# New processing order for the sorted node tiles, and a later step for writing the second group's sort records

A Trainium2 kernel in raw Bass, reviewed for correctness before it was run.

## The reference

~~~python
import numpy as np
import jax
import jax.numpy as jnp
def _softmax(x, axis=-1):
    return jax.nn.softmax(x, axis=axis)
def _gelu(x):
    return jax.nn.gelu(x, approximate=True)
def _silu(x):
    return jax.nn.silu(x)
def _sigmoid(x):
    return jax.nn.sigmoid(x)
def _layernorm(x, axis=-1, eps=1e-05):
    m = jnp.mean(x, axis=axis, keepdims=True)
    v = jnp.var(x, axis=axis, keepdims=True)
    return (x - m) / jnp.sqrt(v + eps)
def _scatter_add(tgt, idx, src, axis=0):
    return tgt.at[idx].add(src)
def _segment_sum(src, seg, n):
    return jax.ops.segment_sum(src, seg, n)
kernel_name = 'mk_adj_resnorm_d1_adj_r2_83be5f'
def setup_inputs(seed: int=0):
    np.random.seed(seed)
    _w = jnp.asarray
    def _rec_inputs():
        import jax
        import jax.numpy as jnp
        _gk = jax.random.key(seed)
        x = -0.0005207 + 1.001 * jax.random.normal(jax.random.fold_in(_gk, 1), (4096, 256), jnp.float32)
        _a = jax.random.bernoulli(jax.random.fold_in(_gk, 2), 0.000488281, (4096, 4096))
        _af = _a.astype(jnp.float32)
        adj = _af
        return (x, adj)
    x, adj = _rec_inputs()
    def _L0_gnn_setup():
        import jax, jax.numpy as jnp
        import numpy as np
        N = 2048
        INPUT_DIM = 256
        KEY_DIM = 64
        OUT_DIM = 256
        N_HEADS = 8
        def _xavier_normal(key, shape, gain):
            fan_in, fan_out = (shape[-2], shape[-1])
            std = gain * (2.0 / (fan_in + fan_out)) ** 0.5
            return jax.random.normal(key, shape, dtype=jnp.float32) * std
        key = jax.random.key(seed)
        kx, ka, kk, kq, kv, ko = jax.random.split(key, 6)
        gain = 2.0 ** 0.5
        node_matrix = jax.random.normal(kx, (N, INPUT_DIM), dtype=jnp.float32)
        adjacency_matrix = jax.random.randint(ka, (N, N), 0, 2).astype(jnp.float32)
        Wks = _xavier_normal(kk, (N_HEADS, INPUT_DIM, KEY_DIM), gain)
        Wqs = _xavier_normal(kq, (N_HEADS, INPUT_DIM, KEY_DIM), gain)
        Wvs = _xavier_normal(kv, (N_HEADS, INPUT_DIM, KEY_DIM), gain)
        Wo = _xavier_normal(ko, (N_HEADS, KEY_DIM, OUT_DIM), gain)
        return {'node_matrix': node_matrix, 'adjacency_matrix': adjacency_matrix, 'Wks': Wks, 'Wqs': Wqs, 'Wvs': Wvs, 'Wo': Wo}
    _L0_gnn_all = _L0_gnn_setup()
    _L0_gnn_in = {k: v for k, v in _L0_gnn_all.items() if k in ('Wks', 'Wqs', 'Wvs', 'Wo')}
    del _L0_gnn_all
    return {'x': x, 'adj': adj, 'L0_gnn_Wks': _L0_gnn_in['Wks'], 'L0_gnn_Wqs': _L0_gnn_in['Wqs'], 'L0_gnn_Wvs': _L0_gnn_in['Wvs'], 'L0_gnn_Wo': _L0_gnn_in['Wo']}
def reference(x, adj, L0_gnn_Wks, L0_gnn_Wqs, L0_gnn_Wvs, L0_gnn_Wo):
    import jax
    import jax.numpy as jnp
    def _L0_gnn_ref(node_matrix, adjacency_matrix, Wks, Wqs, Wvs, Wo):
        import jax, jax.numpy as jnp
        import numpy as np
        N = 2048
        INPUT_DIM = 256
        KEY_DIM = 64
        OUT_DIM = 256
        N_HEADS = 8
        def _xavier_normal(key, shape, gain):
            fan_in, fan_out = (shape[-2], shape[-1])
            std = gain * (2.0 / (fan_in + fan_out)) ** 0.5
            return jax.random.normal(key, shape, dtype=jnp.float32) * std
        n = adjacency_matrix.shape[0]
        adj = jnp.maximum(adjacency_matrix, jnp.eye(n, dtype=adjacency_matrix.dtype))
        keys = jnp.einsum('nj,hjk->hnk', node_matrix, Wks)
        queries = jnp.einsum('nj,hjk->hnk', node_matrix, Wqs)
        values = jnp.einsum('nj,hjk->hnk', node_matrix, Wvs)
        key_dim = Wks.shape[-1]
        atts = jnp.einsum('hqk,hmk->hqm', queries, keys) / key_dim ** 0.5
        atts = atts - 1e+16 * (1.0 - adj)[None, :, :]
        atts = jax.nn.softmax(atts, axis=-1)
        return jnp.einsum('hqm,hmk,hko->qo', atts, values, Wo)
    x = _layernorm(x + _L0_gnn_ref(x, adj, L0_gnn_Wks, L0_gnn_Wqs, L0_gnn_Wvs, L0_gnn_Wo), axis=-1)
    return x
_drawn_inputs = setup_inputs
def setup_inputs(seed=0):
    import zlib
    import numpy as np
    out = dict(_drawn_inputs(seed))
    spreads = {}
    factors = {}
    for name, (base, spread) in spreads.items():
        noise = np.random.default_rng([zlib.crc32(name.encode()), seed]).standard_normal(out[name].shape)
        drawn = base * np.exp(spread * noise) if base else spread * noise
        out[name] = jnp.asarray(drawn.astype(out[name].dtype))
    for name, factor in factors.items():
        out[name] = (out[name] * factor).astype(out[name].dtype)
    return out
~~~

## The kernel before

This version passed the check below.

Parts that the change does not touch are left out, as marked.

~~~python
import numpy as np
import concourse.bass as bass
from concourse import mybir
from contextlib import ExitStack
def graph_attention_resnorm_kernel(nc, x, adj, wks, wqs, wvs, wo, out):
    fp32 = mybir.dt.float32
    bf16 = mybir.dt.bfloat16
    i32 = mybir.dt.int32
    u32 = mybir.dt.uint32
    ALU = mybir.AluOpType
    ACT = mybir.ActivationFunctionType
    AX = mybir.AxisListType
    P = 128
    N, D = x.shape
    H, _, KD = wks.shape
    HK = H * KD
    T = N // P
    DC = D // P
    HC = HK // P
    EPS = 1e-5
    BIG = 1e16
    SCALE = float(KD) ** -0.5
    BANK = 512
    NB = N // BANK
    DIGITS = N // BANK
    KEY = BANK
    SEGS = 4
    SEG = BANK // SEGS
    LEVELS = 3
    BIAS = 127 * KEY
    NEAR = 16
    CAND = LEVELS * SEGS * 8
    GT = 16
    G = T // GT
    CAPS = [12, 5, 5, 4, 4, 4, 3, 3, 3, 3, 2, 2, 2, 2, 2, 1]
    LIMITS = [(0, 1, 12), (1, 3, 5), (3, 6, 4), (6, 10, 3), (10, 15, 2), (15, 16, 1)]
    ORDER = [15, 14, 13, 12, 11, 10, 9, 8, 7, 6, 0, 5, 4, 3, 2, 1] + [GT + i for i in (1, 2, 3, 4, 5, 6, 0, 7, 8, 9, 10, 11, 12, 13, 14, 15)]
    CAP = [CAPS[i % GT] for i in ORDER]
    SLOTS = 25
    def rooms():
        user = [-1] * SLOTS
        plan = []
        for t, c in enumerate(CAP):
            a = min(range(SLOTS - c + 1), key=lambda a: (max(user[a:a + c]), a))
            plan.append((a, max(user[a:a + c]) + 1))
            user[a:a + c] = [t] * c
        return plan
    ROOM = rooms()
    PIECE = 6
    TURNS, TILES, SCANS, BATCH = 4, 8, 6, 3
    EARLY = TURNS * SCANS + 1
    BATCHES = [(a, min(BATCH, T - a)) for a in range(0, T, BATCH)]
    STEPS = 4 + 4 * LEVELS + 1 + 3 * BATCH + 3
    NBAD = 2 * len(BATCHES) + G * len(LIMITS)
    RING = 8
    SIDES = 4
    RESULTS = 6
    X_AHEAD = 2
    LAG = 7
    SORT_AT = 8
    ORDER_AT = 9
    LISTS_AT = 11
    HALF = N // 2
    kv = nc.dram_tensor("kv_table", (N, 2 * HK), fp32, kind="Internal").ap()
    order = nc.dram_tensor("order_table", (N, 1 + NEAR), i32, kind="Internal").ap()
    ctx = ExitStack()
    with ctx:
        def sb(name, shape, dt=fp32):
            return ctx.enter_context(nc.sbuf_tensor(name, shape, dt))
        def sem(name):
            return ctx.enter_context(nc.semaphore(name))
        ident = sb("ident", [P, P])
        digit = sb("digit", [P, DIGITS, P], bf16)
        column = sb("column", [2, BANK], bf16)
        column_lo = sb("column_lo", [1, BANK], bf16)
        ones2 = sb("ones2", [2, P], bf16)
        ones = sb("ones", [P, P], bf16)
        before = sb("before", [P, P], bf16)
        ones_f = sb("ones_f", [P, NEAR * GT])
        degrees = sb("degrees", [P, NEAR, GT])
        nodes = sb("nodes", [P, T], i32)
        w = sb("w", [P, DC, 3 * HK])
        wo_sb = sb("wo_sb", [P, HC, D])
        eps = sb("eps", [P, 1])
        adj_sb = sb("adj_sb", [P, 2, 2, HALF])
        row = sb("row", [P, SIDES, 2 * HK + D])
        xT = sb("xT", [P, 2, DC, P])
        arena = sb("arena", [P, SLOTS, 2 * HK])
        keys = sb("keys", [P, BATCH, SEGS * 8], i32)
        col = sb("col", [P, BATCH, SEGS * 8], i32)
        bits = sb("bits", [P, BATCH, SEGS * 8], i32)
        val = sb("val", [P, LEVELS + 1, BATCH, SEGS * 8])
        expo = sb("expo", [P, BATCH, SEGS * 8], i32)
        power = sb("power", [P, BATCH, SEGS * 8], i32)
        cand = sb("cand", [P, BATCH, CAND])
        cand2 = sb("cand2", [P, BATCH, CAND])
        top = sb("top", [P, BATCH, NEAR])
        listed = sb("listed", [P, BATCH, NEAR])
        rec = sb("rec", [P, T, 1 + NEAR], i32)
        degree = sb("degree", [P, T])
        onehot = sb("onehot", [P, NEAR, GT], bf16)
        place = sb("place", [P, NEAR, GT])
        base = sb("base", [P, 1])
        rank = sb("rank", [P, T], i32)
        srt = sb("srt", [P, T, 1 + NEAR], i32)
        near = sb("near", [P, T, 1 + NEAR], i32)
        mask = sb("mask", [P, T, NEAR])
        crowd = sb("crowd", [P, 2 * len(BATCHES)])
        excess = sb("excess", [P, G * len(LIMITS)])
        bad = sb("bad", [P, NBAD])
        flag = sb("flag", [P, 1], i32)
        spent = row[:].rearrange("p b c -> p (b c)")
        prod = spent[:, 0:PIECE * HK].rearrange("p (a c) -> p a c", c=HK)
        xq = spent[:, PIECE * HK:PIECE * HK + RING * D].rearrange("p (u d) -> p u d", d=D)
        lg = sb("lg", [P, SIDES, CAPS[0], H])
        pr = sb("pr", [P, SIDES, CAPS[0], H])
        mx = sb("mx", [P, SIDES, H])
        sm = sb("sm", [P, SIDES, H])
        inv = sb("inv", [P, SIDES, H])
        o_sb = sb("o_sb", [P, HK])
        oT_sb = sb("oT_sb", [P, HC, P])
        joined_sb = sb("joined_sb", [P, RESULTS, D])
        st = sb("st", [P, SIDES, 6])
        mv4 = sb("mv4", [P, SIDES, 2])
        lnv = sb("lnv", [P, SIDES, 1])
        rs4 = sb("rs4", [P, SIDES, 1])
        less = sb("less", [P, SIDES, 1])
        shift = sb("shift", [P, SIDES, 1])
        logits = adj_sb[:, 0, :, :].rearrange("p h m -> p (h m)")
        kT = adj_sb[0:KD, 1, :, :].rearrange("p h m -> p (h m)")
        spare = arena[:].rearrange("p a c -> p (a c)")
        taken = [0]
        def carve(shape):
            n = int(np.prod(shape[1:]))
            v = spare[0:shape[0], taken[0]:taken[0] + n]
            taken[0] += n
            return v.rearrange("p (a c) -> p a c", c=shape[2]) if len(shape) == 3 else v
        vh = carve([P, T, KD])
        res = carve([P, T, D])
        woh = carve([KD, D])
        k_nat = carve([P, 4, KD])
        wqh = carve([P, DC, KD])
        x_nat = carve([P, D])
        x_natT = carve([P, DC, P])
        qT = carve([KD, P])
        pT = carve([P, 2, BANK])
        o_n = carve([P, KD])
        oT = carve([KD, P])
        nmax = sb("nmax", [P, 1])
        rsum = sb("rsum", [P, 1])
        rinv = sb("rinv", [P, 1])
        stats = sb("stats", [P, 6])
        mv = sb("mv", [P, 2])
        std = sb("std", [P, 1])
        rstd = sb("rstd", [P, 1])
        banks = [ctx.enter_context(nc.psum_tensor(f"bank{i}", [P, BANK], fp32)) for i in range(8)]
        PACK, XT, KV = 0, 2, 4
        XQ_PS, OT_PS, Q_PS, O_PS, Y_PS = 2, 3, 4, 6, 7
        w_in = sem("w_in")
        wq_in = sem("wq_in")
        column_ok = sem("column_ok")
        column_in = sem("column_in")
        adj_used = sem("adj_used")
        kv_copied = sem("kv_copied")
        order_out = sem("order_out")
        order_in = sem("order_in")
        wo_in = sem("wo_in")
        flag_ok = sem("flag_ok")
        sparse_done = sem("sparse_done")
        ident_zero = sem("ident_zero")
        ident_ok = sem("ident_ok")
        before_zero = sem("before_zero")
        sort_consts = sem("sort_consts")
        arena_zero = sem("arena_zero")
        rank_ok = sem("rank_ok")
        near_ok = sem("near_ok")
        joined = sem("joined")
        reusable = sem("reusable")
        pv_ps = sem("pv_ps")
        normed = sem("normed")
        digits_ok = sem("digits_ok")
        diag_ok = sem("diag_ok")
        keys_ok = sem("keys_ok")
        packed = sem("packed")
        xT_ps = sem("xT_ps")
        xT_ok = sem("xT_ok")
        kv_ps = sem("kv_ps")
        onehot_ok = sem("onehot_ok")
        place_ps = sem("place_ps")
        xqT_ps = sem("xqT_ps")
        shifted = sem("shifted")
        xqT_ok = sem("xqT_ok")
        q_ps = sem("q_ps")
        weighted = sem("weighted")
        o_copied = sem("o_copied")
        oT_ps = sem("oT_ps")
        oT_copied = sem("oT_copied")
        y_ps = sem("y_ps")
        bad_ok = sem("bad_ok")
        bad_ps = sem("bad_ps")
        eps_ok = sem("eps_ok")
        exps = sem("exps")
        moments = sem("moments")
        ln_ok = sem("ln_ok")
        rs_ok = sem("rs_ok")
        less_ok = sem("less_ok")
        shift_ok = sem("shift_ok")
        base_ok = sem("base_ok")
        decoded = sem("decoded")
        named = sem("named")
        placed = sem("placed")
        mask_ok = sem("mask_ok")
        excess_ok = sem("excess_ok")
        scores = sem("scores")
        products = sem("products")
        masked = sem("masked")
        maxima = sem("maxima")
        sums = sem("sums")
        inverses = sem("inverses")
        probs = sem("probs")
        half_moments = sem("half_moments")
        bad_part = sem("bad_part")
        x_in = [sem(f"x_in{i}") for i in range(4)]
        adj_in = [sem(f"adj_in{i}") for i in range(2)]
        rows_out = [sem(f"rows_out{i}") for i in range(4)]
        kv_in = [sem(f"kv_in{i}") for i in range(RING)]
        xq_in = [sem(f"xq_in{i}") for i in range(RING)]
        given = [sem(f"given{i}") for i in range(RESULTS)]
        passed_sp = sem("passed_sp")
        passed_pe = sem("passed_pe")
        passed_dve = sem("passed_dve")
        passed_pool = sem("passed_pool")
        g_xT_ok = sem("g_xT_ok")
        g_q_ps = sem("g_q_ps")
        g_res_in = sem("g_res_in")
        g_head_in = sem("g_head_in")
        g_k_in = sem("g_k_in")
        g_kT_ps = sem("g_kT_ps")
        g_kT_ok = sem("g_kT_ok")
        g_q_in = sem("g_q_in")
        g_adj_in = sem("g_adj_in")
        g_qT_ps = sem("g_qT_ps")
        g_qT_ok = sem("g_qT_ok")
        g_diag = sem("g_diag")
        g_bias = sem("g_bias")
        g_s_ps = sem("g_s_ps")
        g_logits = sem("g_logits")
        g_max = sem("g_max")
        g_exp = sem("g_exp")
        g_rinv = sem("g_rinv")
        g_pT_ps = sem("g_pT_ps")
        g_pT_ok = sem("g_pT_ok")
        g_pv = sem("g_pv")
        g_o = sem("g_o")
        g_oT_ps = sem("g_oT_ps")
        g_oT_ok = sem("g_oT_ok")
        g_head_done = sem("g_head_done")
        g_res = sem("g_res")
        g_stats = sem("g_stats")
        g_mv = sem("g_mv")
        g_std = sem("g_std")
# ... lines 262 to 268 left out
        kv_v = kv.rearrange("(t p) c -> t p c", p=P)
        order_g = order.rearrange("(g i p) c -> g p i c", i=GT, p=P)
        kv_h = kv.rearrange("(t p) (g k) -> p t g k", p=P, k=KD)
        kv_b = kv.rearrange("(b t p) (g k) -> b p t g k", p=P, t=4, k=KD)
# ... lines 273 to 284 left out
        def _(sp):
# ... lines 286 to 316 left out
            def read_order(g):
                sp.wait_ge(order_out, (g + 1) * (16 * GT))
                sp.dma_start(srt[:, g * GT:(g + 1) * GT, :], order_g[g, :, :, :]).then_inc(order_in, 16)
            def other_weights():
                for c in range(DC):
# ... lines 322 to 355 left out
        def _(pool):
# ... lines 357 to 365 left out
            nc.gpsimd.memset(ones[:], 1.0).then_inc(sort_consts, 1)
            nc.gpsimd.iota(degrees[:], [[-1, NEAR], [0, GT]], base=NEAR, channel_multiplier=0,
                           allow_small_or_imprecise_dtypes=True).then_inc(sort_consts, 1)
            nc.gpsimd.iota(nodes[:], [[P, T]], base=0, channel_multiplier=1).then_inc(sort_consts, 1)
# ... lines 370 to 374 left out
            def write_order(g):
                pool.wait_ge(rank_ok, g + 1)
                for i in range(g * GT, (g + 1) * GT):
                    nc.gpsimd.indirect_dma_start(order[:, :], bass.IndirectOffsetOnAxis(ap=rank[:, i:i + 1], axis=0),
                                                 rec[:, i, :], None).then_inc(order_out, 16)
# ... lines 380 to 382 left out
            def fetch_x(t):
                place = ORDER[t]
                pool.wait_ge(near_ok, t // GT + 1)
                if t >= RING:
                    pool.wait_ge(y_ps, t - RING + 1)
                nc.gpsimd.indirect_dma_start(xq[:, t % RING, :], None, x[:, :],
                                             bass.IndirectOffsetOnAxis(ap=near[:, place, 0:1], axis=0)).then_inc(xq_in[t % RING], 16)
            def fetch(t):
                place = ORDER[t]
                if ROOM[t][1]:
                    pool.wait_ge(pv_ps, ROOM[t][1])
# ... lines 394 to 397 left out
            def give(t):
                pool.wait_ge(normed, t + 1)
                nc.gpsimd.indirect_dma_start(out[:, :], bass.IndirectOffsetOnAxis(ap=near[:, ORDER[t], 0:1], axis=0),
                                             joined_sb[:, t % RESULTS, :], None).then_inc(given[t % RESULTS], 16)
            for t in range(X_AHEAD):
                fetch_x(t)
            for t in range(T + LAG):
                if t + X_AHEAD < T:
                    fetch_x(t + X_AHEAD)
                if t < T:
                    fetch(t)
                if t == ORDER_AT:
                    write_order(1)
                if t >= LAG:
# ... lines 412 to 416 left out
        def _(pe):
# ... lines 418 to 445 left out
            def places(g):
                flat = onehot[:].rearrange("p d t -> p (d t)")
                pe.wait_ge(onehot_ok, g + 1)
                nc.tensor.matmul(banks[PACK][:, 0:NEAR * GT], ones[:], flat, start=True, stop=True)
                nc.tensor.matmul(banks[PACK][:, NEAR * GT:2 * NEAR * GT], before[:], flat, start=True,
                                 stop=True).then_inc(place_ps, 1)
            def turn(i, first=False, last=False):
# ... lines 453 to 688 left out
        def _(dve):
# ... lines 690 to 753 left out
            def count_degrees(g):
                done = [(i + 1) * STEPS - 3 * (BATCH - size) for i, (a, size) in enumerate(BATCHES) if a < (g + 1) * GT]
                dve.wait_ge(decoded, done[-1])
                nc.vector.tensor_tensor(onehot[:], degree[:, g * GT:(g + 1) * GT].unsqueeze(1).to_broadcast([P, NEAR, GT]),
                                        degrees[:], ALU.is_equal).then_inc(onehot_ok, 1)
            def find_places(g):
                flat = place[:].rearrange("p d t -> p (d t)")
                n = NEAR * GT
                def settled(k):
                    dve.wait_ge(placed, g * 3 + k)
# ... lines 764 to 767 left out
                settled(1)
                nc.vector.tensor_scalar(base[:], base[:], float(GT * P), None, ALU.add).then_inc(base_ok, 1)
                nc.vector.tensor_tensor(flat, flat, banks[PACK][:, n:2 * n], ALU.add).then_inc(placed, 1)
                settled(2)
# ... lines 772 to 774 left out
                with nc.allow_low_precision(reason="whole numbers below N"):
                    nc.vector.tensor_reduce(rank[:, g * GT:(g + 1) * GT], place[:].rearrange("p d t -> p t d"), AX.X,
                                            ALU.add).then_inc(rank_ok, 1)
            def lists(g):
                ts = slice(g * GT, (g + 1) * GT)
                dve.wait_ge(order_in, g * 16 + 16)
                nc.vector.scalar_tensor_tensor(out=near[:, ts, :], in0=srt[:, ts, :], scalar=-1.0, in1=srt[:, ts, :],
                                               op0=ALU.mult, op1=ALU.max).then_inc(near_ok, 1)
                nc.vector.tensor_scalar(mask[:, ts, :], srt[:, ts, 1:], 0.0, -BIG, ALU.is_lt, ALU.mult).then_inc(mask_ok, 1)
                for n, (t0, t1, c) in enumerate(LIMITS):
                    k = g * len(LIMITS) + n
                    nc.vector.tensor_reduce(excess[:, k:k + 1], srt[:, g * GT + t0:g * GT + t1, 1 + c], AX.X,
                                            ALU.max).then_inc(excess_ok, 1)
            def scan(i, j, last=False):
# ... lines 789 to 823 left out
            def soften(t):
                if t < T:
                    s = t % SIDES
                    c = CAP[t]
                    l = lg[:, s, 0:c, :]
                    dve.wait_ge(mask_ok, t // GT + 1)
                    dve.wait_ge(scores, sum(-(-CAP[i] // PIECE) for i in range(t + 1)))
                    nc.vector.scalar_tensor_tensor(out=l, in0=l, scalar=SCALE,
                                                   in1=mask[:, ORDER[t], 0:c].unsqueeze(2).to_broadcast([P, c, H]),
                                                   op0=ALU.mult, op1=ALU.add).then_inc(masked, 1)
                if t:
# ... lines 835 to 939 left out
_INS = ['x', 'adj', 'L0_gnn_Wks', 'L0_gnn_Wqs', 'L0_gnn_Wvs', 'L0_gnn_Wo']
def kernel(**inputs):
# ... lines 942 to 947 left out
    for name in _INS:
        a = _np.ascontiguousarray(inputs[name])
        arrays[f"in_{name}_dram"] = a
        args.append(nc.dram_tensor(f"in_{name}_dram", a.shape, _mybir.dt.from_np(a.dtype), kind="ExternalInput").ap())
    shape = inputs['x'].shape
    args.append(nc.dram_tensor("out_0_dram", shape, _mybir.dt.float32, kind="ExternalOutput").ap())
# ... lines 954 to 957 left out
~~~

## The change

The kernel sorts the nodes of each half by degree into sixteen tiles with fixed neighbour capacities, then streams the 32 tiles through gather, attention, projection and layer norm. The change replaces the nearly monotone processing order `ORDER` with a mixed one, so that heavy and light tiles alternate and the gathers of neighbour rows spread more evenly. `CAP` and the arena plan `ROOM` are derived from `ORDER` and follow it. `ORDER_AT` moves from 9 to 10, so Pool scatters the second group's records one step later, still ahead of the lists at step 11.

~~~diff
--- before.py
+++ after.py
@@ -33,9 +33,9 @@
     GT = 16
     G = T // GT
     CAPS = [12, 5, 5, 4, 4, 4, 3, 3, 3, 3, 2, 2, 2, 2, 2, 1]
     LIMITS = [(0, 1, 12), (1, 3, 5), (3, 6, 4), (6, 10, 3), (10, 15, 2), (15, 16, 1)]
-    ORDER = [15, 14, 13, 12, 11, 10, 9, 8, 7, 6, 0, 5, 4, 3, 2, 1] + [GT + i for i in (1, 2, 3, 4, 5, 6, 0, 7, 8, 9, 10, 11, 12, 13, 14, 15)]
+    ORDER = [7, 15, 8, 10, 6, 1, 13, 4, 0, 11, 14, 12, 9, 3, 5, 2] + [GT + i for i in (14, 11, 6, 0, 15, 1, 10, 9, 4, 12, 5, 7, 8, 2, 13, 3)]
     CAP = [CAPS[i % GT] for i in ORDER]
     SLOTS = 25
     def rooms():
         user = [-1] * SLOTS
@@ -57,9 +57,9 @@
     RESULTS = 6
     X_AHEAD = 2
     LAG = 7
     SORT_AT = 8
-    ORDER_AT = 9
+    ORDER_AT = 10
     LISTS_AT = 11
     HALF = N // 2
     kv = nc.dram_tensor("kv_table", (N, 2 * HK), fp32, kind="Internal").ap()
     order = nc.dram_tensor("order_table", (N, 1 + NEAR), i32, kind="Internal").ap()
~~~

## The check

The check is the build for the chip, then a run in the instruction-level simulator with its race detector on. The run must end, and the outputs must be finite and agree with the reference within bounds. The ways it can end:

A. it passes
B. a data race: two accesses to the same memory (SBUF, PSUM or DRAM) that nothing orders, a PSUM bank conflict among them
C. a semaphore race: a wait that different increments can meet, or an increment or clear that is not ordered with a wait and can change what the wait sees
D. deadlock or hang: instructions wait on each other for ever, whether the build finds the cycle, the simulator stops, or the run times out
E. NaN or inf turns up in an output or on the way
F. wrong values: finite, but they differ from the reference by more than the check allows
G. a read of memory that was never written or still holds another tile's data, or an access out of bounds
H. the build refuses the kernel: no space, an operand or instruction that the hardware rules do not allow, or a check of the builder such as low-precision accumulation
I. the chip stops the program with an error

## The review, before the run

**Order and capacities.** Both halves of the new `ORDER` are permutations of 0..15, the second offset by `GT`. `near`, `mask` and `give` all index by `ORDER[t]`, and `LIMITS` goes by place, so results, masks and overflow flags follow. Group 0 still precedes group 1, so `t // GT + 1` remains the right count for `near_ok` and `mask_ok`. Numerics do not change.

**ORDER_AT = 10.** `write_order(1)` comes after `fetch_x(12)` (y_ps >= 5) and `fetch(10)` (pv_ps >= 6 under the new plan). `rank_ok` reaches 2 from the sort at step 8. The lists at step 11 need only this write and SP's read back. Group 1 is first needed by `fetch_x(16)` at Pool step 14. The move costs waiting at most.

**Results ring.** Tile t's slot in `joined_sb` needs the store of tile t-6, which Pool issues at step t+1. Before it stand `fetch_x(t+3)` (y_ps >= t-4) and `fetch(t+1)`, whose wait is at most pv_ps >= t+1. The PV of tile t precedes its normalisation, so this ring adds no cycle.

**Arena plan.** `fetch(t)` waits `pv_ps >= ROOM[t][1]`, so the plan decides how far Pool runs ahead of PE. Under the old order, the smallest value of t - ROOM[t][1] is 3 (t = 10 to 14 and t = 22 to 25): a fetch never waits for a tile newer than t-4.

The new capacities are 3,1,3,2,3,5,2,4,12,2,2,2,3,4,4,5, then 2,2,3,12,1,5,2,3,4,2,4,3,3,5,2,4. Replaying `rooms()`:
- Tiles 0 to 7 fill slots 0..22.
- Tile 8 (12 slots) takes 0..11 and waits for 5. The distance is 3, as before.
- Tile 9 takes 23..24. Tiles 10 to 13 wait for 6, 6, 7 and 8.
- Tiles 14, 15 and 16 take 0..3, 4..8 and 9..10, each waiting for 9.
- Tile 17 takes 23..24 and waits for 10.
- Tile 18 (3 slots) takes 11..13 and waits for 11.
- Tile 19 needs 12 slots. Every window of 12 among 25 slots touches 11..13: start 0 covers 11, start 13 covers 13, and all others cover 12. The maximum is therefore 18 everywhere, and the plan is (0, 19).

So `fetch(19)` waits for `pv_ps >= 19`, the finished PV of tile 18. Tile 19 gets no lookahead.

**Can tile 18 finish without tile 19's rows?** DVE runs in program order. `soften(t)` first does tile t under `if t < T:`, with `dve.wait_ge(scores, sum(... for i in range(t + 1)))`. Its second half is under `if t:`. The guard `t < T` means it is also called with t = T, so the second half belongs to tile t-1: its sums, inverses and probabilities once the exponentials are back. Those lines are not shown, but this shape is a one-tile software pipeline.

The cycle is then:
- Pool: `fetch(19)` waits for PV of tile 18.
- PE: PV of tile 18 needs the weighted values, and so the probabilities of tile 18.
- DVE: those come in `soften(19)`, after the scores of tile 19.
- The scores of tile 19 need the rows that `fetch(19)` has not issued.

Pool's queue is in order, so nothing later on it can help. Unless tile 18 is weighted before tile 19 is scored, Pool, DVE and PE all stop here.

**Rest of the plan.** From tile 20 on the distances are at least 4, so tile 19 is the only such place. Slot reuse remains guarded by `pv_ps`, which follows both the K reads and the V reads, so no overwrite race appears. The allocator orders memory correctly but does not check that its waits suit the engine pipeline.

Least trusted: `ROOM[19] = (0, 19)` against the one-tile skew in `soften`.

A 8%, B 1%, C 1%, D 87%, E 0.5%, F 1%, G 1%, H 0.5%, I 0%

Forecast: D.

## The result

The version deadlocked.

~~~text
DeadlockException: Deadlock detected!
simulate(): machine quiescent with 21 timeline(s) still parked — deadlock:
  core 0 I-1006: parked on SemWait { wait: SyncWait { sync_type: semaphore, id: 120, ant_name: Some("pv_ps"), wait_mode: sem_ge_imm, wait_value: Some(19), wait_reg: None }, receive_overhead_ns: 8 }
  core 0 I-2384: parked on DeviceAcquire { device: Engine { engine: PE, component: WAIT_STAGE }, role: OTHER, parts: DeviceParts { mask: 65535, mode: 0 } }
  core 0 I-2384: parked on SemWait { wait: SyncWait { sync_type: semaphore, id: 135, ant_name: Some("weighted"), wait_mode: sem_ge_imm, wait_value: Some(19), wait_reg: None }, receive_overhead_ns: 29 }
  core 0 I-2385: parked on DeviceAcquire { device: Engine { engine: PE, component: WAIT_STAGE }, role: OTHER, parts: DeviceParts { mask: 65535, mode: 0 } }
  core 0 I-2386: parked on DeviceAcquire { device: Engine { engine: PE, component: WAIT_STAGE }, role: OTHER, parts: DeviceParts { mask: 65535, mode: 0 } }
  core 0 I-2388: parked on DeviceAcquire { device: Engine { engine: PE, component: WAIT_STAGE }, role: OTHER, parts: DeviceParts { mask: 65535, mode: 0 } }
  core 0 I-3551: parked on SemWait { wait: SyncWait { sync_type: semaphore, id: 132, ant_name: Some("shifted"), wait_mode: sem_ge_imm, wait_value: Some(20), wait_reg: None }, receive_overhead_ns: 8 }
  core 0 I-3553: parked on DeviceAcquire { device: Engine { engine: Activation, component: WAIT_STAGE }, role: OTHER, parts: DeviceParts { mask: 65535, mode: 0 } }
  core 0 I-3555: parked on DeviceAcquire { device: Engine { engine: Activation, component: WAIT_STAGE }, role: OTHER, parts: DeviceParts { mask: 65535, mode: 0 } }
  core 0 I-3557: parked on DeviceAcquire { device: Engine { engine: Activation, component: WAIT_STAGE }, role: OTHER, parts: DeviceParts { mask: 65535, mode: 0 } }
  core 0 I-3559: parked on DeviceAcquire { device: Engine { engine: Activation, component: WAIT_STAGE }, role: OTHER, parts: DeviceParts { mask: 65535, mode: 0 } }
  core 0 I-419: parked on SemWait { wait: SyncWait { sync_type: semaphore, id: 109, ant_name: Some("flag_ok"), wait_mode: sem_ge_imm, wait_value: Some(1), wait_reg: None }, receive_overhead_ns: 0 }
  core 0 I-5305: parked on SemWait { wait: SyncWait { sync_type: semaphore, id: 177, ant_name: Some("kv_in3"), wait_mode: sem_ge_imm, wait_value: Some(256), wait_reg: None }, receive_overhead_ns: 11 }
  Core 0: DVE waits for PL, PL waits for PE, PE waits for DVE.
  The program has branches, so an instruction said to be still to come may never run.
[cut]
~~~

## The repair

A later version passed the same check. Against the failing version:

~~~diff
--- before.py
+++ after.py
@@ -28,19 +28,19 @@
     SEG = BANK // SEGS
     LEVELS = 3
     BIAS = 127 * KEY
     NEAR = 16
     CAND = LEVELS * SEGS * 8
     GT = 16
     G = T // GT
     CAPS = [12, 5, 5, 4, 4, 4, 3, 3, 3, 3, 2, 2, 2, 2, 2, 1]
     LIMITS = [(0, 1, 12), (1, 3, 5), (3, 6, 4), (6, 10, 3), (10, 15, 2), (15, 16, 1)]
-    ORDER = [7, 15, 8, 10, 6, 1, 13, 4, 0, 11, 14, 12, 9, 3, 5, 2] + [GT + i for i in (14, 11, 6, 0, 15, 1, 10, 9, 4, 12, 5, 7, 8, 2, 13, 3)]
+    ORDER = [4, 15, 9, 12, 8, 1, 10, 5, 0, 11, 14, 13, 7, 3, 6, 2] + [GT + i for i in (13, 1, 14, 10, 3, 4, 6, 8, 5, 9, 11, 12, 2, 7, 15, 0)]
     CAP = [CAPS[i % GT] for i in ORDER]
     SLOTS = 25
     def rooms():
         user = [-1] * SLOTS
         plan = []
         for t, c in enumerate(CAP):
             a = min(range(SLOTS - c + 1), key=lambda a: (max(user[a:a + c]), a))
             plan.append((a, max(user[a:a + c]) + 1))
             user[a:a + c] = [t] * c
~~~

## Why

**The fault.** The new `ORDER` changes `CAP`, and `rooms()` derives from `CAP` the wait that each tile's gather makes: `pool.wait_ge(pv_ps, ROOM[t][1])`. For tile 19 that wait names the tile directly before it.

Replaying `rooms()` with the new capacities:
- Before tile 18, slots 0..10 were last taken by tiles 14, 15 and 16. Slot 11 was last taken by tile 8, and slots 12..13 by tile 10.
- Tile 18 needs 3 slots and takes 11..13, waiting for 11.
- Tile 19 is the 12-slot tile, place `GT + 0`. A window of 12 in 25 slots starts at 0..13. Start 0 contains slot 11, start 13 contains slot 13, and every other start contains slot 12.
- So every window contains a slot of tile 18. The maximum is 18 everywhere, and the plan is `(0, 19)`.

**The cycle**, with each wait placed ahead of what it holds back:
- Pool: in `fetch(19)` the wait `pv_ps` >= 19 stands before tile 19's gathers. I-1006 is parked there.
- PE: I-2384 is parked on `weighted` >= 19. This fits the PV matmul of tile 18, the nineteenth, which would raise `pv_ps` to 19.
- DVE: I-5305 is parked on `kv_in3` >= 256. Tiles 3, 11 and 19 share index 3 modulo `RING`, and their capacities 2 + 2 + 12 make 16 gathers of 16 each, which is 256. So DVE wants all of tile 19's rows, and in its order the weighting of tile 18 comes later.

The tool states the same ring: "DVE waits for PL, PL waits for PE, PE waits for DVE." Activation, parked on `shifted` >= 20, fits a wait for tile 19's shifted scores and is a consequence. I-419 waits on `flag_ok`, which is not part of the ring.

The plan is correct about memory. It does not know that DVE takes up a new tile's rows before it finishes weighting the previous tile.

**The repair.** Only the `ORDER` line changes, and it removes the cycle. Replayed, its capacities are 4,1,3,2,3,5,2,4,12,2,2,2,3,4,3,5, then 2,5,2,2,4,4,3,3,4,3,2,2,5,3,1,12. Tile 19 now needs 2 slots, takes 17..18 and waits for 13. The second 12-slot tile comes last, as tile 31. It takes 5..16 and waits for 26, while tiles 28, 29 and 30 lie outside that window.

Among the tiles that wait on `pv_ps` (`if ROOM[t][1]:`), the smallest value of t − `ROOM[t][1]` is 3, at tiles 8 and 9. The version that passed before the change also had a smallest value of 3. In the failing version it was 0 at tile 19.

This is a real cure for this order: the impossible wait is gone and no check is weakened. `rooms()` is unchanged, however, so another order could produce such a wait again.

`ORDER_AT = 10` stays in the version that passed, so it does not deadlock by itself, and the cycle above does not pass through it.

**Not settled.** No run shows whether a distance of 1 or 2 would pass. The DVE, PE and gather lines that raise `weighted`, `pv_ps` and `kv_in` are left out. Their step per tile is inferred from the wait values, which all fit.

## On a chip

It would hang on a chip as well: the three waits are semaphore waits in the program itself, and each can be met only after another of them. This rests on the code and the tool message, and on the Trainium skill's "Debugging Trainium Hangs", which lists an unsatisfiable set of semaphore waits among the causes of a hang.

## The review in hindsight

The review was right, in the letter and in the place. The step that decided it was replaying `rooms()` for every tile instead of trusting that a plan derived from `ORDER` must be safe. That gave `(0, 19)` for tile 19, and the run shows exactly `pv_ps` >= 19.

The second step was reading the skew from `if t < T:` and `if t:` in `soften`, with the missing lines named as missing. The run confirms that skew: `weighted` had not reached 19 while DVE stood at tile 19's rows.

The review quoted the `scores` wait in `soften` as the point DVE must pass. The printed DVE stop is the `kv_in3` wait for the rows those scores need. The cycle is the same.

The review also cleared `ORDER_AT = 10`, which the repaired version keeps.

## What to carry to other kernels

When a change reorders work whose buffer slots come from a planner, replay the planner and list, for each item, how far back its wait reaches. Compare the smallest distance with the skew of the consuming engines: a wait on the item directly before deadlocked here because DVE takes up the next item's data before finishing the previous one. Look first at the widest items, since a small item placed in the middle of the arena can lie in every window a wide one could use. A plan that prevents overwriting is not thereby free of cycles.
